# A change to a kernel

A Trainium2 kernel in Tile for eight cores. Each change is traced through the code before it is run; then its result is given, and at the end why.

## The inputs

From the reference program:

~~~python
kernel_name = 'mk_macaron_d1_jaxref_r8_72aaf0'
_drawn_inputs = setup_float32
def setup_float32(seed: int=0):
    np.random.seed(seed)
    _w = jnp.asarray
    def _L0_attn_setup():
        import jax, jax.numpy as jnp
        import numpy as np
        N_HEADS = 16
        ROPE_BASE = 10000.0
        def _rope(x):
            B, L, H, Dh = x.shape
            half = Dh // 2
            inv_freq = 1.0 / ROPE_BASE ** (jnp.arange(0, half, dtype=jnp.float32) / half)
            ang = jnp.arange(L, dtype=jnp.float32)[:, None] * inv_freq[None, :]
            cos = jnp.concatenate([jnp.cos(ang), jnp.cos(ang)], axis=-1).astype(x.dtype)
            sin = jnp.concatenate([jnp.sin(ang), jnp.sin(ang)], axis=-1).astype(x.dtype)
            cos = cos[None, :, None, :]
            sin = sin[None, :, None, :]
            x1, x2 = (x[..., :half], x[..., half:])
            rot = jnp.concatenate([-x2, x1], axis=-1)
            return x * cos + rot * sin
        key = jax.random.key(0)
        k1, k2, k3 = jax.random.split(key, 3)
        B, L, D = (2, 256, 128)
        x = jax.random.normal(k1, (B, L, D), dtype=jnp.float32)
        w_qkv = jax.random.normal(k2, (3 * D, D), dtype=jnp.float32) * D ** (-0.5)
        w_out = jax.random.normal(k3, (D, D), dtype=jnp.float32) * D ** (-0.5)
        return {'x': x, 'w_qkv': w_qkv, 'w_out': w_out}
    _L0_attn_in = _L0_attn_setup()
    def _L0_ffn_setup():
        import jax, jax.numpy as jnp
        import numpy as np
        B, S, D, E, F = (2, 256, 128, 14, 256)
        key = jax.random.key(0)
        k = jax.random.split(key, 4)
        h = jax.random.normal(k[0], (B, S, D), dtype=jnp.float32)
        router_w = jax.random.normal(k[1], (D, E), dtype=jnp.float32) * 0.02
        w1 = jax.random.uniform(k[2], (E, D, F), dtype=jnp.float32, minval=-1.0, maxval=1.0) * float(np.sqrt(6.0 / D))
        w2 = jax.random.uniform(k[3], (E, F, D), dtype=jnp.float32, minval=-1.0, maxval=1.0) * float(np.sqrt(6.0 / F))
        b1 = jnp.zeros((E, F), dtype=jnp.float32)
        b2 = jnp.zeros((E, D), dtype=jnp.float32)
        return {'h': h, 'router_w': router_w, 'w1': w1, 'b1': b1, 'w2': w2, 'b2': b2}
    _L0_ffn_in = _L0_ffn_setup()
    _d = {'L0_attn_x': _L0_attn_in['x'], 'L0_attn_w_qkv': _L0_attn_in['w_qkv'], 'L0_attn_w_out': _L0_attn_in['w_out'], 'L0_ffn_router_w': _L0_ffn_in['router_w'], 'L0_ffn_w1': _L0_ffn_in['w1'], 'L0_ffn_b1': _L0_ffn_in['b1'], 'L0_ffn_w2': _L0_ffn_in['w2'], 'L0_ffn_b2': _L0_ffn_in['b2']}
    _x0 = _d['L0_attn_x']
    _d['L0_attn_x'] = jax.random.normal(jax.random.fold_in(jax.random.key(0), 1), (4, 1024, 128), dtype=_x0.dtype)
    del _x0
    return _d
def setup_float32(seed=0):
    import zlib
    import numpy as np
    out = dict(_drawn_inputs(seed))
    spreads = {'L0_ffn_b1': (0.0, 0.711), 'L0_ffn_b2': (0.0, 0.684)}
    factors = {}
    for name, (base, spread) in spreads.items():
        noise = np.random.default_rng([zlib.crc32(name.encode()), seed]).standard_normal(out[name].shape)
        drawn = base * np.exp(spread * noise) if base else spread * noise
        out[name] = jnp.asarray(drawn.astype(out[name].dtype))
    for name, factor in factors.items():
        out[name] = (out[name] * factor).astype(out[name].dtype)
    return out
def setup_inputs():
    return {k: jnp.asarray(v).astype(jnp.bfloat16) for k, v in setup_float32(0).items()}
~~~

## The kernel

This version passes the check below.

~~~python
import numpy as np
import ml_dtypes
import concourse.tile as tile
from concourse import mybir
import concourse.bass as bass
from concourse.libnrt import (
    PhysicalAddress,
    get_dma_mask_from_physical,
    logical_to_physical_core_id,
)
BF = mybir.dt.bfloat16
F32 = mybir.dt.float32
U32 = mybir.dt.uint32
AF = mybir.ActivationFunctionType
OP = mybir.AluOpType
ENG = mybir.EngineType
NE = 14
SCALE = 8.0 ** -0.5
def input_shard_spec():
    return {"L0_attn_x": (("core_a", "core_b"), "hbm", None)}
def _tables():
    p = np.arange(128)
    d = p % 8
    inv = 1.0 / 10000.0 ** (np.arange(4, dtype=np.float32) / 4.0)
    ang = np.arange(1024, dtype=np.float32)[:, None] * inv[None, :].astype(np.float32)
    c, s = np.cos(ang), np.sin(ang)
    cos = c[:, d % 4].T
    sin = s[:, d % 4].T
    tab = np.zeros((2, 128, 1024), np.float32)
    for h in range(2):
        tab[h, :, :512] = cos[:, h * 512 : h * 512 + 512]
        tab[h, :, 512:] = sin[:, h * 512 : h * 512 + 512]
    cf = np.zeros((128, 160), np.float32)
    cf[:, :14] = np.arange(14)[None, :]
    for j in range(4):
        cf[:, 14 + j] = ((p % 32) // 8 == j).astype(np.float32)
    cf[:, 18:22] = -0.5
    cf[:, 22] = np.e
    cf[:, 32:160] = np.eye(128)
    cb = np.eye(128).astype(np.float32)
    sel = np.zeros((NE, NE, 128), np.float32)
    for e in range(NE):
        sel[e, e, :] = 1.0
    bf = ml_dtypes.bfloat16
    return tab.astype(bf), cf, cb.astype(bf), sel.astype(bf)
def kernel(tc, ins, outs):
    nc = tc.nc
    x_in, out = ins["L0_attn_x"], outs[0]
    tab_np, cf_np, cb_np, sel_np = _tables()
    tab_d = nc.inline_tensor(tab_np, name="rope_tab")
    cf_d = nc.inline_tensor(cf_np, name="const_f32")
    cb_d = nc.inline_tensor(cb_np, name="const_bf16")
    sel_d = nc.inline_tensor(sel_np, name="const_sel")
    pid = nc.sync.partition_id()
    with (
        tc.sbuf_pool(name="const", bufs=1) as cp,
        tc.sbuf_pool(name="work", bufs=2) as wp,
        tc.sbuf_pool(name="probs", bufs=6) as prp,
        tc.psum_pool(name="ps", bufs=1) as pp,
    ):
        x0 = cp.tile([128, 4, 128], BF, name="x0")
        nc.sync.dma_start(out=x0[:], in_=x_in[0].rearrange("(t p) d -> p t d", p=128))
        cf = cp.tile([128, 160], F32, name="cf")
        nc.scalar.dma_start(out=cf[:], in_=cf_d[:, :])
        cb = cp.tile([128, 128], BF, name="cb")
        nc.scalar.dma_start(out=cb[:], in_=cb_d[:, :])
        rw = cp.tile([128, NE], BF, name="rw")
        nc.scalar.dma_start(out=rw[:], in_=ins["L0_ffn_router_w"][:, :])
        sel = cp.tile([NE, NE, 128], BF, name="sel")
        nc.scalar.dma_start(out=sel[:], in_=sel_d[:, :, :])
        w1 = cp.tile([128, NE, 256], BF, name="w1")
        w1d = ins["L0_ffn_w1"][:, :, :].rearrange("e d f -> d e f")
        nc.sync.dma_start(out=w1[:, :7], in_=w1d[:, :7])
        nc.sync.dma_start(out=w1[:, 7:], in_=w1d[:, 7:])
        bias = cp.tile([NE, 384], BF, name="bias")
        nc.scalar.dma_start(out=bias[:, :256], in_=ins["L0_ffn_b1"][:, :])
        nc.scalar.dma_start(out=bias[:, 256:], in_=ins["L0_ffn_b2"][:, :])
        w2 = cp.tile([128, NE, 2, 128], BF, name="w2")
        w2d = ins["L0_ffn_w2"][:, :, :].rearrange("e (p c) d -> p e c d", c=2)
        nc.sync.dma_start(out=w2[:, :7], in_=w2d[:, :7])
        nc.sync.dma_start(out=w2[:, 7:], in_=w2d[:, 7:])
        wq = cp.tile([128, 4, 128], BF, name="wq")
        nc.scalar.dma_start(
            out=wq[:, :3], in_=ins["L0_attn_w_qkv"][:, :].rearrange("(c p) d -> p c d", p=128)
        )
        nc.scalar.dma_start(out=wq[:, 3], in_=ins["L0_attn_w_out"][:, :])
        tab = cp.tile([128, 1024], BF, name="tab")
        nc.sync.dma_start(
            out=tab[:], in_=tab_d[bass.ds(pid % 2, 1), :, :].rearrange("o p f -> p (o f)")
        )
        ident = cb[:]
        identf = cf[:, 32:160]
        iota = cf[:, :NE]
        neghalf = cf[:, 18:22]
        w1v = w1[:].rearrange("d e (f c) -> d e c f", c=2)
        b1v = bias[:, :256].rearrange("e (f c) -> e c f", c=2)
        b2v = bias[:, 256:]
        vaug = cp.tile([128, 8, 4, 4, 32], BF, name="vaug")
        vflat = vaug[:].rearrange("p k i (w jj) c -> p k (i w) jj c", jj=2)
        nc.vector.memset(vaug[:], 0.0)
        for jj in range(2):
            nc.vector.memset(vflat[:, :, :, jj, 16 * jj + 8 : 16 * jj + 9], 1.0)
        wT = cp.tile([128, 6, 128], BF, name="wT")
        def prep_weights():
            pw = pp.tile([128, 4, 128], BF, tag="o", name="pw")
            for c in range(4):
                nc.tensor.transpose(pw[:, c], wq[:, c], ident)
            nc.scalar.copy(wT[:, :4], pw[:])
            for c in range(2):
                src = wT[:, c].rearrange("p (h t u) -> p h t u", t=2, u=4)
                dst = wT[:, 4 + c].rearrange("p (h t u) -> p h t u", t=2, u=4)
                nc.gpsimd.tensor_scalar(dst[:, :, 0], src[:, :, 1], -1.0, 1.0, op0=OP.mult, op1=OP.mult)
                nc.gpsimd.tensor_copy(dst[:, :, 1], src[:, :, 0])
        def layernorm(xs, T):
            st = wp.tile([128, T, 6], F32, tag=f"st{T}", name="st")
            mv = wp.tile([128, T, 2], F32, tag=f"mv{T}", name="mv")
            for t in range(T):
                nc.vector.bn_stats(st[:, t], xs[:, t])
                nc.vector.bn_aggr(mv[:, t], st[:, t])
            ve = wp.tile([128, T], F32, tag=f"ve{T}", name="ve")
            nc.vector.tensor_scalar(ve[:], mv[:, :, 1], 1e-5, None, op0=OP.add)
            rs = wp.tile([128, T], F32, tag=f"rs{T}", name="rs")
            nc.gpsimd.tensor_tensor(rs[:], ve[:], neghalf[:, :T], op=OP.pow)
            h = wp.tile([128, T, 128], BF, tag=f"h{T}", name="h")
            for t in range(T):
                nc.vector.tensor_scalar(
                    h[:, t], xs[:, t], mv[:, t, 0:1], rs[:, t : t + 1], op0=OP.subtract, op1=OP.mult
                )
            return h
        def transposed(h, T, key):
            ps = pp.tile([128, T, 128], BF, tag="m", name="psT")
            for t in range(T):
                nc.tensor.transpose(ps[:, t], h[:, t], ident)
            hT = wp.tile([128, T * 128], BF, tag=f"hT{key}", name="hT")
            nc.vector.tensor_copy(hT[:], ps[:].rearrange("p t n -> p (t n)"))
            return hT
        def front(xs, T, use_act):
            n = T * 128
            h = layernorm(xs, T)
            yield
            hT = transposed(h, T, f"f{T}")
            lg = pp.tile([128, T, 16], F32, tag="m", name="lg")
            for t in range(T):
                nc.tensor.matmul(lg[:, t, :NE], hT[:, t * 128 : t * 128 + 128], rw[:], start=True, stop=True)
            ls = wp.tile([128, T, NE], F32, tag=f"ls{T}", name="ls")
            nc.vector.tensor_copy(ls[:], lg[:, :, :NE])
            yield
            mx = wp.tile([128, T, 8], F32, tag=f"mx{T}", name="mx")
            ix = wp.tile([128, T, 8], U32, tag=f"ix{T}", name="ix")
            oh = wp.tile([128, T, NE], BF, tag=f"oh{T}", name="oh")
            for t in range(T):
                nc.vector.max(mx[:, t], ls[:, t])
                nc.vector.max_index(ix[:, t], mx[:, t], ls[:, t])
            ixf = wp.tile([128, T], F32, tag=f"ixf{T}", name="ixf")
            nc.vector.tensor_copy(ixf[:], ix[:, :, 0])
            for t in range(T):
                nc.vector.tensor_scalar(oh[:, t], iota, ixf[:, t : t + 1], None, op0=OP.is_equal)
            po = pp.tile([NE, n], BF, tag="m", name="po")
            for t in range(T):
                nc.tensor.transpose(po[:, t * 128 : t * 128 + 128], oh[:, t], ident)
            ohT = wp.tile([NE, n], BF, tag=f"ohT{T}", name="ohT")
            nc.vector.tensor_copy(ohT[:], po[:])
            yield
            sh = wp.tile([128, T, NE], F32, tag=f"sh{T}", name="sh")
            nc.gpsimd.tensor_tensor(
                sh[:], ls[:], mx[:, :, 0:1].to_broadcast([128, T, NE]), op=OP.subtract
            )
            ex = wp.tile([128, T, NE], F32, tag=f"ex{T}", name="ex")
            if use_act:
                nc.scalar.activation(ex[:], sh[:], AF.Exp)
            else:
                nc.gpsimd.tensor_tensor(
                    ex[:], cf[:, 22:23].unsqueeze(1).to_broadcast([128, T, NE]), sh[:], op=OP.pow
                )
            return hT, ohT, ex
        def gate(ex, T):
            sm = wp.tile([128, T], F32, tag=f"sm{T}", name="sm")
            nc.vector.reduce_sum(sm[:], ex[:], axis=mybir.AxisListType.X)
            gw = wp.tile([128, T], F32, tag=f"gw{T}", name="gw")
            nc.vector.reciprocal(gw[:], sm[:])
            nc.vector.tensor_scalar(gw[:], gw[:], 0.5, None, op0=OP.mult)
            return gw
        def moe(xs, T, res, hT, ohT, gw_of, mode):
            n = T * 128
            M = wp.tile([128, NE, n], BF, tag=f"M{T}", name="M")
            xm = wp.tile([128, NE, n], BF, tag=f"xm{T}", name="xm")
            hid = pp.tile([128, 2, n], F32, tag="hid", name="hid")
            if mode == "dma":
                dr = tc.dram_tile([NE, n], BF)
                nc.sync.dma_start(out=dr[:, :], in_=ohT)
                nc.sync.dma_start(
                    out=M[:].rearrange("p e n -> p (e n)"),
                    in_=dr.rearrange("e n -> (e n)").unsqueeze(0).to_broadcast([128, NE * n]),
                )
                yield
            per = 1024 // n if mode == "pe" else 4
            for e0 in range(0, NE, per):
                es = range(e0, min(e0 + per, NE))
                ee = slice(e0, es[-1] + 1)
                hb = hT.unsqueeze(1).to_broadcast([128, len(es), n])
                if mode == "pe":
                    pm = pp.tile([128, per, n], F32, tag="S", name="pm", bufs=2)
                    for e in es:
                        nc.tensor.matmul(pm[:, e - e0], sel[:, e], ohT, start=True, stop=True)
                    nc.scalar.copy(M[:, ee], pm[:, : len(es)])
                nc.vector.tensor_tensor(xm[:, ee], M[:, ee], hb, op=OP.mult)
                for e in es:
                    for c in range(2):
                        nc.tensor.matmul(
                            hid[:, c], w1v[:, e, c], xm[:, e], start=(e == 0 and c == 0), stop=False,
                            skip_group_check=True,
                        )
                    if mode == "dma" and e % 2:
                        yield
            for c in range(2):
                nc.tensor.matmul(hid[:, c], b1v[:, c], ohT, start=False, stop=(c == 1), skip_group_check=True)
            yield
            g = wp.tile([128, 2, n], BF, tag=f"g{T}", name="g")
            nc.scalar.activation(g[:], hid[:], AF.Gelu)
            yield
            gm = wp.tile([128, NE, 2, n], BF, tag=f"gm{T}", name="gm")
            if T == 1:
                po2 = pp.tile([128, 128], F32, tag="o", name="po2")
            else:
                po2 = pp.tile([128, n], F32, tag="o", name="po2")
            for e0 in range(0, NE, 2):
                nc.vector.tensor_tensor(
                    gm[:, e0 : e0 + 2],
                    M[:, e0 : e0 + 2].unsqueeze(2).to_broadcast([128, 2, 2, n]),
                    g[:].unsqueeze(1).to_broadcast([128, 2, 2, n]),
                    op=OP.mult,
                )
                for e in (e0, e0 + 1):
                    for c in range(2):
                        first = e == 0 and c == 0
                        if T == 1:
                            nc.tensor.matmul(po2[:], gm[:, e, c], w2[:, e, c], start=first, stop=False)
                        else:
                            nc.tensor.matmul(po2[:], w2[:, e, c], gm[:, e, c], start=first, stop=False)
                yield
            if T == 1:
                nc.tensor.matmul(po2[:], ohT, b2v, start=False, stop=True)
                gw = gw_of()
                nc.vector.scalar_tensor_tensor(
                    res[:, 0], po2[:], gw[:, 0:1], xs[:, 0], op0=OP.mult, op1=OP.add
                )
                return
            nc.tensor.matmul(po2[:], b2v, ohT, start=False, stop=True)
            oT = wp.tile([128, n], BF, tag=f"oT{T}", name="oT")
            if mode == "pe":
                nc.scalar.copy(oT[:], po2[:])
            else:
                nc.vector.tensor_copy(oT[:], po2[:])
            pb = pp.tile([128, T, 128], BF, tag="m", name="pb")
            for t in range(T):
                nc.tensor.transpose(pb[:, t], oT[:, t * 128 : t * 128 + 128], ident)
            gw = gw_of()
            for t in range(T):
                nc.vector.scalar_tensor_tensor(
                    res[:, t], pb[:, t], gw[:, t : t + 1], xs[:, t], op0=OP.mult, op1=OP.add
                )
        def run(g):
            while True:
                try:
                    next(g)
                except StopIteration as s:
                    return s.value
        x1 = cp.tile([128, 4, 128], F32, name="x1")
        qm = cp.tile([128, 4, 512], BF, name="qm")
        kvo = [cp.tile([128, 512], BF, name=f"kvo{g}") for g in range(2)]
        kvr = [cp.tile([128, 512], BF, name=f"kvr{g}") for g in range(2)]
        def qkv(g):
            ts = slice(2 * g, 2 * g + 2)
            h2 = layernorm(x1[:, ts], 2)
            hT = transposed(h2, 2, "a")
            s = slice(g * 256, g * 256 + 256)
            cos, sin = tab[:, s], tab[:, 512 + g * 256 : 768 + g * 256]
            for c in (1, 0):
                pq = pp.tile([128, 2, 256], F32, tag="o" if c else "hid", name="pq")
                nc.tensor.matmul(pq[:, 0], wT[:, c], hT[:], start=True, stop=True)
                nc.tensor.matmul(pq[:, 1], wT[:, 4 + c], hT[:], start=True, stop=True)
                a = wp.tile([128, 256], F32, tag="ra", name="ra")
                b = wp.tile([128, 256], F32, tag="rb", name="rb")
                nc.vector.tensor_tensor(a[:], pq[:, 0], cos, op=OP.mult)
                nc.vector.tensor_tensor(b[:], pq[:, 1], sin, op=OP.mult)
                if c == 0:
                    q = wp.tile([128, 256], BF, tag="q", name="q")
                    nc.vector.tensor_tensor(q[:], a[:], b[:], op=OP.add)
                    for j in range(4):
                        nc.vector.tensor_scalar(
                            qm[:, j, s], q[:], cf[:, 14 + j : 15 + j], None, op0=OP.mult
                        )
                else:
                    nc.vector.tensor_tensor(kvo[g][:, :256], a[:], b[:], op=OP.add)
                    pv = pp.tile([128, 2, 128], F32, tag="m", name="pv")
                    for t in range(2):
                        nc.tensor.matmul(pv[:, t], hT[:, t * 128 : t * 128 + 128], wT[:, 2], start=True, stop=True)
                    nc.scalar.copy(kvo[g][:, 256:], pv[:].rearrange("p t d -> p (t d)"))
        def expand_v(src, slot):
            v = src[:, 256:].rearrange("p (t iw jj d) -> p t iw jj d", t=2, iw=8, jj=2)
            for jj in range(2):
                nc.gpsimd.tensor_copy(
                    vflat[:, 2 * slot : 2 * slot + 2, :, jj, 16 * jj : 16 * jj + 8], v[:, :, :, jj]
                )
        def phys(logical):
            return PhysicalAddress.from_phys(logical_to_physical_core_id(logical))
        def hop(arm, rank):
            base = arm.logical - arm.logical % 8
            dst = phys(base + rank)
            return dst, get_dma_mask_from_physical(arm.pa.phys, dst.phys)
        def exchange(g):
            with tc.collective(
                replica_groups=[list(range(8))], shared_outs=[kvr[g][:]], sems=1, stream=f"x{g}"
            ) as cc:
                (rs,) = cc.sems
                for arm in tc.SwitchCoreId([ENG.Pool], n=128):
                    dst, mask = hop(arm, arm.logical % 8 ^ 1)
                    cc.remote_dma(
                        kvr[g][:], kvo[g][:], remote_sem=rs, pid=dst.pnc, routing_id=dst.rid,
                        dma_engine_mask=mask,
                    )
                    cc.wait_inc(rs, mask.bit_count(), acquire=[kvr[g][:]])
        hT4, ohT4, ex4 = run(front(x0, 4, False))
        gws = []
        def gw4(g):
            if not gws:
                gws.append(gate(ex4, 4))
            return gws[0][:, 2 * g : 2 * g + 2]
        prep_weights()
        for g in range(2):
            s = slice(g * 256, g * 256 + 256)
            ts = slice(2 * g, 2 * g + 2)
            run(moe(x0[:, ts], 2, x1[:, ts], hT4[:, s], ohT4[:, s], lambda: gw4(g), "pe"))
            qkv(g)
            expand_v(kvo[g], 2 * g)
            exchange(g)
            expand_v(kvr[g], 2 * g + 1)
        x2 = cp.tile([128, 4, 128], F32, name="x2")
        xo = cp.tile([128, 4, 128], BF, name="xo")
        kts = []
        for g in range(2):
            for src in (kvo[g], kvr[g]):
                kts += [src[:, :128], src[:, 128:256]]
        def attend(t0, T):
            QB = T * 128
            nk = 512 // QB
            qs = slice(t0 * 128, t0 * 128 + QB)
            acc = pp.tile([128, 2, QB], F32, tag="acc", name="acc")
            first = [True] * 4
            pend = None
            def pv(pts, k0, j, last):
                for kk in range(nk):
                    for i in range(4):
                        r = slice(32 * i, 32 * i + 32)
                        nc.tensor.matmul(
                            acc[r, j // 2], vaug[:, k0 + kk, i, j], pts[i // 2][:, i % 2, kk],
                            start=first[i], stop=last and kk == nk - 1, skip_group_check=True,
                        )
                        first[i] = False
            for k0 in range(0, 8, nk):
                for j in range(4):
                    pts = []
                    for ih in range(2):
                        sp = pp.tile([128, 2, nk, QB], F32, tag="S", name="sp", bufs=2)
                        for kk in range(nk):
                            for i2 in range(2):
                                i = ih * 2 + i2
                                r = slice(32 * i, 32 * i + 32)
                                nc.tensor.matmul(
                                    sp[:, i2, kk], kts[k0 + kk][r], qm[r, j, qs], start=True, stop=True
                                )
                        pt = prp.tile([128, 2, nk, QB], BF, tag="pt", name="pt")
                        nc.scalar.activation(pt[:], sp[:], AF.Exp, scale=SCALE)
                        pts.append(pt)
                        if ih == 0 and pend:
                            pv(*pend, False)
                            pend = None
                        yield
                    pend = (pts, k0, j)
            pv(*pend, True)
            of = wp.tile([128, 2, QB], F32, tag=f"of{T}", name="of")
            nc.vector.tensor_copy(of[:], acc[:])
            yield
            for t in range(T):
                tt = t0 + t
                pt_ = pp.tile([128, 2, 128], F32, tag="m", name="ptT")
                for w in range(2):
                    nc.tensor.transpose(pt_[:, w], of[:, w, t * 128 : t * 128 + 128], identf)
                pt5 = pt_[:].rearrange("p w (i jj c) -> p w i jj c", i=4, jj=2)
                rc = wp.tile([128, 2, 8], F32, tag="rc", name="rc")
                nc.vector.reciprocal(rc[:], pt_[:].rearrange("p w (h c) -> p w h c", c=16)[:, :, :, 8])
                ot = wp.tile([128, 128], BF, tag="ot", name="ot")
                o5 = ot[:].rearrange("p (i w jj d) -> p i w jj d", i=4, w=2, jj=2)
                rc5 = rc[:].rearrange("p w (i jj) -> p w i jj", jj=2)
                for w in range(2):
                    nc.vector.tensor_tensor(
                        o5[:, :, w], pt5[:, w, :, :, :8],
                        rc5[:, w].unsqueeze(3).to_broadcast([128, 4, 2, 8]), op=OP.mult,
                    )
                pa = pp.tile([128, 128], BF, tag="m", name="pa")
                nc.tensor.transpose(pa[:], ot[:], ident)
                at = wp.tile([128, 128], BF, tag="at", name="at")
                nc.vector.tensor_copy(at[:], pa[:])
                pj = pp.tile([128, 128], F32, tag="m", name="pj")
                nc.tensor.matmul(pj[:], at[:], wT[:, 3], start=True, stop=True)
                nc.vector.tensor_tensor(x2[:, tt], pj[:], x1[:, tt], op=OP.add)
                yield
        def ffn2(t0, T, use_act, mode):
            ts = slice(t0, t0 + T)
            hT, ohT, ex = yield from front(x2[:, ts], T, use_act)
            yield
            yield from moe(x2[:, ts], T, xo[:, ts], hT[:], ohT[:], lambda: gate(ex, T), mode)
        def both(main, side):
            side = list(side)
            for _ in main:
                while side:
                    try:
                        next(side[0])
                        break
                    except StopIteration:
                        side.pop(0)
            return side
        run(attend(0, 2))
        rest = both(attend(2, 1), [ffn2(0, 2, True, "dma")])
        rest = both(attend(3, 1), rest + [ffn2(2, 1, True, "dma")])
        for g in rest:
            run(g)
        run(ffn2(3, 1, False, "pe"))
        allx = cp.tile([128, 8, 512], BF, name="allx")
        xof = xo[:].rearrange("p t d -> p (t d)")
        nc.gpsimd.tensor_copy(allx[:, 0], xof)
        with tc.collective(replica_groups=[list(range(8))], shared_outs=[allx[:]], sems=1, stream="gather") as cc:
            (rs,) = cc.sems
            base_masks = None
            for arm in tc.SwitchCoreId([ENG.Pool], n=128):
                rank = arm.logical % 8
                if rank != 0:
                    dst, mask = hop(arm, 0)
                    cc.remote_dma(
                        allx[:, rank], xof, remote_sem=rs, pid=dst.pnc, routing_id=dst.rid, dma_engine_mask=mask
                    )
                else:
                    cc.wait_entry_barrier(synchronizes=[])
                    base = arm.logical
                    tot = 0
                    for r in range(1, 8):
                        tot += get_dma_mask_from_physical(phys(base + r).phys, arm.pa.phys).bit_count()
                    cc.wait_inc(rs, tot, acquire=[allx[:]])
        outv = out[:, :, :].rearrange("b (h t p) d -> p (b h) t d", h=2, p=128)
        with tc.If(pid == 0):
            for r in range(8):
                nc.sync.dma_start(out=outv[:, r], in_=allx[:, r].rearrange("p (t d) -> p t d", t=4))
~~~

## The check

Each version is built for the chip and then run in the instruction-level simulator with its race detector on. The run must end, and the outputs must be finite and agree with the reference within bounds. A version can fail by a data race, a semaphore race, a deadlock, NaN or inf, wrong values, a read of memory that it has not written, or a refusal by the build. The simulator fills memory that was never written with NaN and refuses most reads of bytes that still belong to an earlier tile. Tile gives a tile its slot at its first write; tiles of one tag take their slots in the order in which the code first writes them, while other ready work may be reordered; a deadlock over slots is found when the kernel is built.

## Change 1, to the kernel above

~~~diff
--- before.py
+++ after.py
@@ -23,7 +23,9 @@
     d = p % 8
     inv = 1.0 / 10000.0 ** (np.arange(4, dtype=np.float32) / 4.0)
     ang = np.arange(1024, dtype=np.float32)[:, None] * inv[None, :].astype(np.float32)
-    c, s = np.cos(ang), np.sin(ang)
+    perm = (4 * np.arange(128)[None, :] + np.arange(4)[:, None]).reshape(-1)
+    perm = np.concatenate([perm, 512 + perm])
+    c, s = np.cos(ang)[perm], np.sin(ang)[perm]
     cos = c[:, d % 4].T
     sin = s[:, d % 4].T
     tab = np.zeros((2, 128, 1024), np.float32)
@@ -42,13 +44,13 @@
     for e in range(NE):
         sel[e, e, :] = 1.0
     bf = ml_dtypes.bfloat16
-    return tab.astype(bf), cf, cb.astype(bf), sel.astype(bf)
+    blob = np.concatenate([cf.view(bf), cb.astype(bf)], axis=1)
+    return tab.astype(bf), blob, sel.astype(bf)
 def kernel(tc, ins, outs):
     nc = tc.nc
     x_in, out = ins["L0_attn_x"], outs[0]
-    tab_np, cf_np, cb_np, sel_np = _tables()
+    tab_np, cb_np, sel_np = _tables()
     tab_d = nc.inline_tensor(tab_np, name="rope_tab")
-    cf_d = nc.inline_tensor(cf_np, name="const_f32")
     cb_d = nc.inline_tensor(cb_np, name="const_bf16")
     sel_d = nc.inline_tensor(sel_np, name="const_sel")
     pid = nc.sync.partition_id()
@@ -59,45 +61,49 @@
         tc.psum_pool(name="ps", bufs=1) as pp,
     ):
         x0 = cp.tile([128, 4, 128], BF, name="x0")
-        nc.sync.dma_start(out=x0[:], in_=x_in[0].rearrange("(t p) d -> p t d", p=128))
-        cf = cp.tile([128, 160], F32, name="cf")
-        nc.scalar.dma_start(out=cf[:], in_=cf_d[:, :])
-        cb = cp.tile([128, 128], BF, name="cb")
-        nc.scalar.dma_start(out=cb[:], in_=cb_d[:, :])
+        nc.sync.dma_start(out=x0[:], in_=x_in[0].rearrange("(p t) d -> p t d", t=4))
+        cblob = cp.tile([128, 448], BF, name="cblob")
+        nc.scalar.dma_start(out=cblob[:], in_=cb_d[:, :])
+        w1 = cp.tile([128, NE, 256], BF, name="w1")
+        nc.sync.dma_start(out=w1[:], in_=ins["L0_ffn_w1"][:, :, :].rearrange("e d f -> d e f"))
         rw = cp.tile([128, NE], BF, name="rw")
         nc.scalar.dma_start(out=rw[:], in_=ins["L0_ffn_router_w"][:, :])
         sel = cp.tile([NE, NE, 128], BF, name="sel")
         nc.scalar.dma_start(out=sel[:], in_=sel_d[:, :, :])
-        w1 = cp.tile([128, NE, 256], BF, name="w1")
-        w1d = ins["L0_ffn_w1"][:, :, :].rearrange("e d f -> d e f")
-        nc.sync.dma_start(out=w1[:, :7], in_=w1d[:, :7])
-        nc.sync.dma_start(out=w1[:, 7:], in_=w1d[:, 7:])
         bias = cp.tile([NE, 384], BF, name="bias")
-        nc.scalar.dma_start(out=bias[:, :256], in_=ins["L0_ffn_b1"][:, :])
-        nc.scalar.dma_start(out=bias[:, 256:], in_=ins["L0_ffn_b2"][:, :])
-        w2 = cp.tile([128, NE, 2, 128], BF, name="w2")
-        w2d = ins["L0_ffn_w2"][:, :, :].rearrange("e (p c) d -> p e c d", c=2)
-        nc.sync.dma_start(out=w2[:, :7], in_=w2d[:, :7])
-        nc.sync.dma_start(out=w2[:, 7:], in_=w2d[:, 7:])
+        nc.gpsimd.dma_start(out=bias[:, :256], in_=ins["L0_ffn_b1"][:, :])
+        nc.gpsimd.dma_start(out=bias[:, 256:], in_=ins["L0_ffn_b2"][:, :])
         wq = cp.tile([128, 4, 128], BF, name="wq")
         nc.scalar.dma_start(
             out=wq[:, :3], in_=ins["L0_attn_w_qkv"][:, :].rearrange("(c p) d -> p c d", p=128)
         )
         nc.scalar.dma_start(out=wq[:, 3], in_=ins["L0_attn_w_out"][:, :])
+        w2 = cp.tile([128, NE, 2, 128], BF, name="w2")
+        nc.sync.dma_start(
+            out=w2[:], in_=ins["L0_ffn_w2"][:, :, :].rearrange("e (p c) d -> p e c d", c=2)
+        )
         tab = cp.tile([128, 1024], BF, name="tab")
         nc.sync.dma_start(
             out=tab[:], in_=tab_d[bass.ds(pid % 2, 1), :, :].rearrange("o p f -> p (o f)")
         )
-        ident = cb[:]
+        cf = cblob[:, :320].bitcast(F32)
+        ident = cblob[:, 320:448]
         identf = cf[:, 32:160]
         iota = cf[:, :NE]
         neghalf = cf[:, 18:22]
         w1v = w1[:].rearrange("d e (f c) -> d e c f", c=2)
         b1v = bias[:, :256].rearrange("e (f c) -> e c f", c=2)
         b2v = bias[:, 256:]
+        warm = cp.tile([128, 512], BF, name="warm")
+        nc.vector.memset(warm[:], 0.0)
+        def keep_warm(k, tag="acc"):
+            for _ in range(k):
+                pz = pp.tile([128, 512], F32, tag=tag, name="pz")
+                nc.tensor.matmul(pz[:], warm[:, :128], warm[:], start=True, stop=True)
         vaug = cp.tile([128, 8, 4, 4, 32], BF, name="vaug")
         vflat = vaug[:].rearrange("p k i (w jj) c -> p k (i w) jj c", jj=2)
-        nc.vector.memset(vaug[:], 0.0)
+        nc.gpsimd.memset(vaug[:, :4], 0.0)
+        nc.vector.memset(vaug[:, 4:], 0.0)
         for jj in range(2):
             nc.vector.memset(vflat[:, :, :, jj, 16 * jj + 8 : 16 * jj + 9], 1.0)
         wT = cp.tile([128, 6, 128], BF, name="wT")
@@ -116,11 +122,13 @@
             mv = wp.tile([128, T, 2], F32, tag=f"mv{T}", name="mv")
             for t in range(T):
                 nc.vector.bn_stats(st[:, t], xs[:, t])
+            for t in range(T):
                 nc.vector.bn_aggr(mv[:, t], st[:, t])
             ve = wp.tile([128, T], F32, tag=f"ve{T}", name="ve")
             nc.vector.tensor_scalar(ve[:], mv[:, :, 1], 1e-5, None, op0=OP.add)
             rs = wp.tile([128, T], F32, tag=f"rs{T}", name="rs")
             nc.gpsimd.tensor_tensor(rs[:], ve[:], neghalf[:, :T], op=OP.pow)
+            yield
             h = wp.tile([128, T, 128], BF, tag=f"h{T}", name="h")
             for t in range(T):
                 nc.vector.tensor_scalar(
@@ -136,25 +144,27 @@
             return hT
         def front(xs, T, use_act):
             n = T * 128
-            h = layernorm(xs, T)
+            h = yield from layernorm(xs, T)
             yield
             hT = transposed(h, T, f"f{T}")
+            yield
             lg = pp.tile([128, T, 16], F32, tag="m", name="lg")
             for t in range(T):
                 nc.tensor.matmul(lg[:, t, :NE], hT[:, t * 128 : t * 128 + 128], rw[:], start=True, stop=True)
             ls = wp.tile([128, T, NE], F32, tag=f"ls{T}", name="ls")
             nc.vector.tensor_copy(ls[:], lg[:, :, :NE])
-            yield
             mx = wp.tile([128, T, 8], F32, tag=f"mx{T}", name="mx")
             ix = wp.tile([128, T, 8], U32, tag=f"ix{T}", name="ix")
             oh = wp.tile([128, T, NE], BF, tag=f"oh{T}", name="oh")
             for t in range(T):
                 nc.vector.max(mx[:, t], ls[:, t])
+            for t in range(T):
                 nc.vector.max_index(ix[:, t], mx[:, t], ls[:, t])
             ixf = wp.tile([128, T], F32, tag=f"ixf{T}", name="ixf")
             nc.vector.tensor_copy(ixf[:], ix[:, :, 0])
             for t in range(T):
                 nc.vector.tensor_scalar(oh[:, t], iota, ixf[:, t : t + 1], None, op0=OP.is_equal)
+            yield
             po = pp.tile([NE, n], BF, tag="m", name="po")
             for t in range(T):
                 nc.tensor.transpose(po[:, t * 128 : t * 128 + 128], oh[:, t], ident)
@@ -172,7 +182,7 @@
                 nc.gpsimd.tensor_tensor(
                     ex[:], cf[:, 22:23].unsqueeze(1).to_broadcast([128, T, NE]), sh[:], op=OP.pow
                 )
-            return hT, ohT, ex
+            return hT[:], ohT[:], ex
         def gate(ex, T):
             sm = wp.tile([128, T], F32, tag=f"sm{T}", name="sm")
             nc.vector.reduce_sum(sm[:], ex[:], axis=mybir.AxisListType.X)
@@ -180,81 +190,95 @@
             nc.vector.reciprocal(gw[:], sm[:])
             nc.vector.tensor_scalar(gw[:], gw[:], 0.5, None, op0=OP.mult)
             return gw
-        def moe(xs, T, res, hT, ohT, gw_of, mode):
+        def masks_by_dma(ohT, T):
             n = T * 128
             M = wp.tile([128, NE, n], BF, tag=f"M{T}", name="M")
+            dr = tc.dram_tile([NE, n], BF)
+            nc.sync.dma_start(out=dr[:, :], in_=ohT)
+            nc.sync.dma_start(
+                out=M[:].rearrange("p e n -> p (e n)"),
+                in_=dr.rearrange("e n -> (e n)").unsqueeze(0).to_broadcast([128, NE * n]),
+            )
+            return M
+        def moe_up(T, hT, ohT, M, hid_tag, per):
+            n = T * 128
             xm = wp.tile([128, NE, n], BF, tag=f"xm{T}", name="xm")
-            hid = pp.tile([128, 2, n], F32, tag="hid", name="hid")
-            if mode == "dma":
-                dr = tc.dram_tile([NE, n], BF)
-                nc.sync.dma_start(out=dr[:, :], in_=ohT)
-                nc.sync.dma_start(
-                    out=M[:].rearrange("p e n -> p (e n)"),
-                    in_=dr.rearrange("e n -> (e n)").unsqueeze(0).to_broadcast([128, NE * n]),
-                )
-                yield
-            per = 1024 // n if mode == "pe" else 4
-            for e0 in range(0, NE, per):
-                es = range(e0, min(e0 + per, NE))
-                ee = slice(e0, es[-1] + 1)
-                hb = hT.unsqueeze(1).to_broadcast([128, len(es), n])
-                if mode == "pe":
+            hid = pp.tile([128, 2, n], F32, tag=hid_tag, name="hid")
+            by_pe = M is None
+            if by_pe:
+                M = wp.tile([128, NE, n], BF, tag=f"M{T}", name="M")
+            chunks = [range(e0, min(e0 + per, NE)) for e0 in range(0, NE, per)]
+            def prepare(es):
+                ee = slice(es[0], es[-1] + 1)
+                if by_pe:
                     pm = pp.tile([128, per, n], F32, tag="S", name="pm", bufs=2)
                     for e in es:
-                        nc.tensor.matmul(pm[:, e - e0], sel[:, e], ohT, start=True, stop=True)
+                        nc.tensor.matmul(pm[:, e - es[0]], sel[:, e], ohT, start=True, stop=True)
                     nc.scalar.copy(M[:, ee], pm[:, : len(es)])
-                nc.vector.tensor_tensor(xm[:, ee], M[:, ee], hb, op=OP.mult)
+                nc.vector.tensor_tensor(
+                    xm[:, ee], M[:, ee], hT.unsqueeze(1).to_broadcast([128, len(es), n]), op=OP.mult
+                )
+            def up(es):
                 for e in es:
                     for c in range(2):
                         nc.tensor.matmul(
                             hid[:, c], w1v[:, e, c], xm[:, e], start=(e == 0 and c == 0), stop=False,
                             skip_group_check=True,
                         )
-                    if mode == "dma" and e % 2:
-                        yield
+            prepare(chunks[0])
+            for k in range(len(chunks)):
+                if k + 1 < len(chunks):
+                    prepare(chunks[k + 1])
+                up(chunks[k])
+                yield
             for c in range(2):
                 nc.tensor.matmul(hid[:, c], b1v[:, c], ohT, start=False, stop=(c == 1), skip_group_check=True)
-            yield
-            g = wp.tile([128, 2, n], BF, tag=f"g{T}", name="g")
+            return hid, M
+        def moe_gelu(hid, T):
+            g = wp.tile([128, 2, T * 128], BF, tag=f"g{T}", name="g")
             nc.scalar.activation(g[:], hid[:], AF.Gelu)
-            yield
+            return g
+        def moe_down(xs, T, res, ohT, ex, M, g, on_act):
+            n = T * 128
             gm = wp.tile([128, NE, 2, n], BF, tag=f"gm{T}", name="gm")
-            if T == 1:
-                po2 = pp.tile([128, 128], F32, tag="o", name="po2")
-            else:
-                po2 = pp.tile([128, n], F32, tag="o", name="po2")
-            for e0 in range(0, NE, 2):
+            po2 = pp.tile([128, n], F32, tag="o", name="po2")
+            step = 2 if T == 2 else 4
+            gw = None
+            for e0 in range(0, NE, step):
+                ne = min(step, NE - e0)
                 nc.vector.tensor_tensor(
-                    gm[:, e0 : e0 + 2],
-                    M[:, e0 : e0 + 2].unsqueeze(2).to_broadcast([128, 2, 2, n]),
-                    g[:].unsqueeze(1).to_broadcast([128, 2, 2, n]),
+                    gm[:, e0 : e0 + ne],
+                    M[:, e0 : e0 + ne].unsqueeze(2).to_broadcast([128, ne, 2, n]),
+                    g[:].unsqueeze(1).to_broadcast([128, ne, 2, n]),
                     op=OP.mult,
                 )
-                for e in (e0, e0 + 1):
+                for e in range(e0, e0 + ne):
                     for c in range(2):
                         first = e == 0 and c == 0
                         if T == 1:
                             nc.tensor.matmul(po2[:], gm[:, e, c], w2[:, e, c], start=first, stop=False)
                         else:
                             nc.tensor.matmul(po2[:], w2[:, e, c], gm[:, e, c], start=first, stop=False)
-                yield
+                if e0 + ne < NE:
+                    yield
+            gw = gate(ex, T)
             if T == 1:
                 nc.tensor.matmul(po2[:], ohT, b2v, start=False, stop=True)
-                gw = gw_of()
                 nc.vector.scalar_tensor_tensor(
                     res[:, 0], po2[:], gw[:, 0:1], xs[:, 0], op0=OP.mult, op1=OP.add
                 )
                 return
             nc.tensor.matmul(po2[:], b2v, ohT, start=False, stop=True)
+            yield
             oT = wp.tile([128, n], BF, tag=f"oT{T}", name="oT")
-            if mode == "pe":
+            if on_act:
                 nc.scalar.copy(oT[:], po2[:])
             else:
                 nc.vector.tensor_copy(oT[:], po2[:])
             pb = pp.tile([128, T, 128], BF, tag="m", name="pb")
             for t in range(T):
                 nc.tensor.transpose(pb[:, t], oT[:, t * 128 : t * 128 + 128], ident)
-            gw = gw_of()
+            yield
             for t in range(T):
                 nc.vector.scalar_tensor_tensor(
                     res[:, t], pb[:, t], gw[:, t : t + 1], xs[:, t], op0=OP.mult, op1=OP.add
@@ -271,12 +295,13 @@
         kvr = [cp.tile([128, 512], BF, name=f"kvr{g}") for g in range(2)]
         def qkv(g):
             ts = slice(2 * g, 2 * g + 2)
-            h2 = layernorm(x1[:, ts], 2)
+            h2 = yield from layernorm(x1[:, ts], 2)
             hT = transposed(h2, 2, "a")
+            yield
             s = slice(g * 256, g * 256 + 256)
             cos, sin = tab[:, s], tab[:, 512 + g * 256 : 768 + g * 256]
             for c in (1, 0):
-                pq = pp.tile([128, 2, 256], F32, tag="o" if c else "hid", name="pq")
+                pq = pp.tile([128, 2, 256], F32, tag="hid", name="pq")
                 nc.tensor.matmul(pq[:, 0], wT[:, c], hT[:], start=True, stop=True)
                 nc.tensor.matmul(pq[:, 1], wT[:, 4 + c], hT[:], start=True, stop=True)
                 a = wp.tile([128, 256], F32, tag="ra", name="ra")
@@ -296,6 +321,7 @@
                     for t in range(2):
                         nc.tensor.matmul(pv[:, t], hT[:, t * 128 : t * 128 + 128], wT[:, 2], start=True, stop=True)
                     nc.scalar.copy(kvo[g][:, 256:], pv[:].rearrange("p t d -> p (t d)"))
+                    yield
         def expand_v(src, slot):
             v = src[:, 256:].rearrange("p (t iw jj d) -> p t iw jj d", t=2, iw=8, jj=2)
             for jj in range(2):
@@ -320,21 +346,64 @@
                         dma_engine_mask=mask,
                     )
                     cc.wait_inc(rs, mask.bit_count(), acquire=[kvr[g][:]])
-        hT4, ohT4, ex4 = run(front(x0, 4, False))
-        gws = []
-        def gw4(g):
-            if not gws:
-                gws.append(gate(ex4, 4))
-            return gws[0][:, 2 * g : 2 * g + 2]
+        def both(main, side):
+            side = list(side)
+            for _ in main:
+                for g in list(side):
+                    try:
+                        next(g)
+                    except StopIteration:
+                        side.remove(g)
+            return side
+        def alternate(*gens):
+            both(gens[0], gens[1:])
+            for g in gens[1:]:
+                run(g)
+        class Result:
+            def __init__(self, g):
+                self.g, self.v = g, None
+            def __iter__(self):
+                self.v = yield from self.g
+        order = tc.manual_schedule(engines={ENG.PE, ENG.Activation, ENG.DVE})
+        order.__enter__()
+        ts = [slice(0, 2), slice(2, 4)]
+        keep_warm(8)
+        fr = [Result(front(x0[:, ts[g]], 2, True)) for g in range(2)]
+        f0, f1 = (iter(f) for f in fr)
+        next(f0)
+        next(f1)
+        next(f0)
+        next(f0)
+        keep_warm(2)
+        next(f1)
+        next(f0)
+        next(f1)
+        keep_warm(2)
+        next(f0)
+        next(f1)
+        run(f0)
+        next(f1)
+        run(f1)
         prep_weights()
-        for g in range(2):
-            s = slice(g * 256, g * 256 + 256)
-            ts = slice(2 * g, 2 * g + 2)
-            run(moe(x0[:, ts], 2, x1[:, ts], hT4[:, s], ohT4[:, s], lambda: gw4(g), "pe"))
-            qkv(g)
+        hT0, ohT0, ex0 = fr[0].v
+        hT1, ohT1, ex1 = fr[1].v
+        M1 = masks_by_dma(ohT1, 2)
+        hid0, M0 = run(moe_up(2, hT0, ohT0, None, "hid", 4))
+        g0 = moe_gelu(hid0, 2)
+        u1 = Result(moe_up(2, hT1, ohT1, M1, "acc", 4))
+        d0 = moe_down(x0[:, ts[0]], 2, x1[:, ts[0]], ohT0, ex0, M0, g0, True)
+        alternate(d0, iter(u1))
+        hid1, _ = u1.v
+        g1 = moe_gelu(hid1, 2)
+        def send(g):
+            yield from qkv(g)
             expand_v(kvo[g], 2 * g)
             exchange(g)
             expand_v(kvr[g], 2 * g + 1)
+        def second():
+            yield from moe_down(x0[:, ts[1]], 2, x1[:, ts[1]], ohT1, ex1, M1, g1, False)
+            yield from send(1)
+        side = both(send(0), [second()])
         x2 = cp.tile([128, 4, 128], F32, name="x2")
         xo = cp.tile([128, 4, 128], BF, name="xo")
         kts = []
@@ -372,11 +441,12 @@
                         pt = prp.tile([128, 2, nk, QB], BF, tag="pt", name="pt")
                         nc.scalar.activation(pt[:], sp[:], AF.Exp, scale=SCALE)
                         pts.append(pt)
-                        if ih == 0 and pend:
-                            pv(*pend, False)
-                            pend = None
-                        yield
+                        if ih == 0:
+                            yield
+                    if pend:
+                        pv(*pend, False)
                     pend = (pts, k0, j)
+                    yield
             pv(*pend, True)
             of = wp.tile([128, 2, QB], F32, tag=f"of{T}", name="of")
             nc.vector.tensor_copy(of[:], acc[:])
@@ -405,28 +475,41 @@
                 nc.tensor.matmul(pj[:], at[:], wT[:, 3], start=True, stop=True)
                 nc.vector.tensor_tensor(x2[:, tt], pj[:], x1[:, tt], op=OP.add)
                 yield
-        def ffn2(t0, T, use_act, mode):
-            ts = slice(t0, t0 + T)
-            hT, ohT, ex = yield from front(x2[:, ts], T, use_act)
-            yield
-            yield from moe(x2[:, ts], T, xo[:, ts], hT[:], ohT[:], lambda: gate(ex, T), mode)
-        def both(main, side):
-            side = list(side)
-            for _ in main:
-                while side:
-                    try:
-                        next(side[0])
-                        break
-                    except StopIteration:
-                        side.pop(0)
-            return side
-        run(attend(0, 2))
-        rest = both(attend(2, 1), [ffn2(0, 2, True, "dma")])
-        rest = both(attend(3, 1), rest + [ffn2(2, 1, True, "dma")])
-        for g in rest:
+        def ffn2_up(t0, T):
+            hT, ohT, ex = yield from front(x2[:, t0 : t0 + T], T, True)
+            M = masks_by_dma(ohT, T)
+            for _ in range(6):
+                yield
+            hid, _ = yield from moe_up(T, hT, ohT, M, "hid", 2 * (3 - T))
+            yield
+            return hid, M, ohT, ex
+        def ffn2_down(t0, T, hid, M, ohT, ex):
+            g = moe_gelu(hid, T)
+            yield
+            s = slice(t0, t0 + T)
+            yield from moe_down(x2[:, s], T, xo[:, s], ohT, ex, M, g, False)
+        def ffn2(t0, T):
+            hid, M, ohT, ex = yield from ffn2_up(t0, T)
+            yield from ffn2_down(t0, T, hid, M, ohT, ex)
+        def last():
+            hT, ohT, ex = yield from front(x2[:, 3:4], 1, False)
+            hid, M = yield from moe_up(1, hT, ohT, None, "acc", 8)
+            g = moe_gelu(hid, 1)
+            yield
+            yield from moe_down(x2[:, 3:4], 1, xo[:, 3:4], ohT, ex, M, g, False)
+        def chain(*gens):
+            for g in gens:
+                yield from g
+        side = both(attend(0, 2), side)
+        side = both(attend(2, 1), side + [ffn2(0, 2)])
+        mid = Result(ffn2_up(2, 1))
+        side = both(attend(3, 1), side + [iter(mid)])
+        for g in side:
             run(g)
-        run(ffn2(3, 1, False, "pe"))
+        alternate(last(), ffn2_down(2, 1, *mid.v))
+        order.__exit__(None, None, None)
         allx = cp.tile([128, 8, 512], BF, name="allx")
+        nc.gpsimd.memset(allx[:, 1:], 0.0)
         xof = xo[:].rearrange("p t d -> p (t d)")
         nc.gpsimd.tensor_copy(allx[:, 0], xof)
         with tc.collective(replica_groups=[list(range(8))], shared_outs=[allx[:]], sems=1, stream="gather") as cc:
@@ -446,7 +529,6 @@
                     for r in range(1, 8):
                         tot += get_dma_mask_from_physical(phys(base + r).phys, arm.pa.phys).bit_count()
                     cc.wait_inc(rs, tot, acquire=[allx[:]])
-        outv = out[:, :, :].rearrange("b (h t p) d -> p (b h) t d", h=2, p=128)
-        with tc.If(pid == 0):
-            for r in range(8):
-                nc.sync.dma_start(out=outv[:, r], in_=allx[:, r].rearrange("p (t d) -> p t d", t=4))
+        outv = out[:, :, :].rearrange("b (h p t) d -> p (b h) (t d)", h=2, t=4)
+        for r in range(8):
+            [nc.sync, nc.scalar][r % 2].dma_start(out=outv[:, r], in_=allx[:, r])
~~~

### Trace

1. The diff in order.
   - `_tables`: cos/sin rows permuted; cf and cb packed into one bf16 blob.
   - Loads: `x0` becomes `(p t)`; `cblob`, `w1`, `w2` and `bias` load differently.
   - `warm`/`keep_warm` use tag "acc"; the `vaug` memset is split over Pool and DVE.
   - `layernorm`, `front`, `moe_*` and `qkv` become generators; `pq` moves to "hid".
   - PE, Activation and DVE go under `tc.manual_schedule`, with interleaving by `both`/`alternate`.
   - `attend`: the place of `pv` and the yields.
   - `ffn2_up`, `ffn2_down`, `last`: tags "hid", "acc", "o", "m", "S".
   - `allx[:, 1:]` is zeroed; every core stores `out`, with a new layout.

2. Token order. Does RoPE still match? `x0` tile t, partition p holds token 4p+t. Column t*128+p of `hT` therefore needs angle 4p+t. `perm` flattened at t*128+p is 4p+t, and its second half adds 512, matching `h*512`. Examples: column 0 is token 0, column 129 is token 5, column 511 is token 511. The output view `(h p t) -> p (b h) (t d)` places t*128+d of partition p at token 4p+t. The attention has no causal mask, so key order does not matter. Values line up.

3. The blob. `cf.view(bf)` is (128, 320) and `cb` adds 128, giving 448, the tile width. The F32 bitcast covers bytes 0 to 1279, from the tile's start, so it is 4-byte aligned as the Trainium skill's SBUF page requires of an operand. Is any half-word a NaN in bf16? Small integers, -0.5 and 1.0 have zero low halves; float32 e is 0x402DF854, and 0xF854 is finite. Nothing is lost.

4. PSUM space. "S" is 4096 bytes times 2 slots, or 4 banks. "o", "m", "hid" and "acc" are at most 2048 bytes each: `pq` 2*256*4 = 2048, `pz` 512*4 = 2048. Eight banks in total. `pm` with per=8, n=128 is still 4096.

5. Slot order under the manual schedule: can a tile's first write come before the last reader of the earlier tile of its tag? In `front`, `psT`, `lg` and `po` are each consumed before the next yield. `pb` is not: its transposes come before a yield and its `scalar_tensor_tensor` after. That is dangerous if another generator writes "m" there. Three uses have T=2.
   - `d0`: its partner `u1` uses only "acc", with M1 supplied. No "m".
   - `second`: it takes three steps beside `send(0)`, which yields after the statistics, the transpose and the c=1 part. These are chunk steps 1 to 3. Its `pb` step is 8, beside attend yield 5. `attend(0,2)` writes "m" only after 32 yields. Safe.
   - `ffn2(0,2)`: traced next.

6. `attend(·,1)` has nk=4, so 2*4*2 = 16 yields, one after `of`, one after its tile: 18. `ffn2(0,2)` steps: 1–5 front, 6–11 the six idle yields, 12–18 the seven up chunks. So 18 steps pass with `attend(2,1)`. In `attend(3,1)`: tick 1 is step 19 (biases), tick 2 the Gelu releasing "hid", ticks 3–8 down chunks, tick 9 `b2v`, tick 10 `pb`, tick 11 the reads. `mid` at tick 10 is in its idle yields 6 to 11, with no "m"; `attend` at that point is in its score loop. So `pb` drains before "m" is wanted again. `mid` first writes "hid" at tick 12, ten ticks after its release. No cycle.

7. The tail. `mid` takes chunk yields 12–15, one at 16, and returns at 17 of 18, so `mid.v` is a full tuple. In `alternate(last(), ffn2_down(...))`, the down side holds "hid" until its Gelu at step 1 and writes "o" from step 2 to step 5. `last` reaches "o" at step 9. `last` puts hid in "acc", free after the last attend's `of` copy. SBUF T=1 tags see exactly two tiles, mid and last, against bufs=2.

8. Other tag holders. `hid0` on "hid" is read by `g0` before `send(0)` takes `pq`. `hid1` on "acc" is read by `g1` before `attend(0,2)`. The `pz` tiles finish earlier. The T=2 work tags get a third user only in `ffn2(0,2)`, after `d0` and `second` have emitted their last readers. `pt` holds two pending plus two current of six.

9. Are `kvo[1]`, `kvr[1]` and `vaug` written in code order before their readers? `attend(0,2)` has nk=2 and yields 8 times per k0; k0=4 starts after yield 16. `second` enters with 3 steps done, writes `x1` and starts `send(1)` at step 9, fills `kvo[1]` at 11, and does q, exchange and both `expand_v` calls at step 12, which is attend yield 9. So all of g=1 is emitted before k0=4. The pend flush also sees `vaug[:, 4:]` written. Queries `qm[..., 256:]` are read only by the later attends.

10. Accumulation. `pv` still runs once per (k0, j), only later; `first` is per quadrant. In `moe_up`, only e=0, c=0 starts; c=1 shares the bank and finds cleared bits, so it overwrites, as the Trainium skill's PSUM page states. `prepare` of the next chunk ahead of `up` touches S and `xm` only, and two S slots suffice. The interleaved groups are in different banks ("acc"/"o", "hid"/"o").

11. Operands. Pool touches `vaug`, `wT`, `sh`, `ex`, `rs` and `allx` among others, all SBUF. `warm` is set before the first matmul, and `pz` is read by nobody. `Result.__iter__` stores the return value even when `run` later meets an exhausted generator. `hT[:]` and `ohT[:]` are returned as APs, while `front` itself slices the tiles. Chunks of T=1 down are 4, 4, 4, 2, a total of 14.

12. The final gather. On rank 0, can the new zeroing overwrite or race with arriving slots? The memset precedes the collective, and `allx` is in `shared_outs`; rank 0 waits on the entry barrier, then on `rs` with `acquire=[allx[:]]`. The stores follow the collective. On ranks 1–7 the stores read slot 0 and zeros, all written, so no NaN. Their `out` holds partial data. The passing version stored nothing there, so only core 0's copy can have been compared. Whether `out` is one buffer per core is not printed; were it shared, eight writers would race. The full-shape view on every core and the zeroing fit a private copy.

13. Weighing: no slot cycle, unwritten read or index error came out. The riskiest access is `pb` held over a yield, closed by the idle `for _ in range(6): yield`. The residue is the unconditional store and the order of the memset against remote writes, the latter closed by `shared_outs=[allx[:]]`. The forecast is a pass.

Verdict before the run: it passes the check (chance of passing: 77 in 100).

### Result

The version passed the check.

## Why change 1 passed

A near version deadlocked:

~~~text
concourse.bass_interp.DeadlockException: Deadlock detected!
Tile pq_449 (needed by I-450, InstMatmult from kernel.py::305) is waiting for a slot of tag 'o' of pool 'ps' (bufs=1); all of that tag's slots are held by po2_430.
If the tiles on a line above must be live at the same time, raise bufs= for their tag or give some of them another tag.
Core 0, ins I-451, InstMatmult from kernel.py::306 deadlocked waiting for instruction I-450, InstMatmult from kernel.py::305 to start in instruction I-451
Core 0, ins I-454, InstTensorTensor from kernel.py::309 deadlocked waiting for instruction I-451, InstMatmult from kernel.py::306 to complete in instruction I-454
[cut]
~~~

From that version to this one:

~~~diff
--- before.py
+++ after.py
@@ -302,5 +302,5 @@
             cos, sin = tab[:, s], tab[:, 512 + g * 256 : 768 + g * 256]
             for c in (1, 0):
-                pq = pp.tile([128, 2, 256], F32, tag="o", name="pq")
+                pq = pp.tile([128, 2, 256], F32, tag="hid", name="pq")
                 nc.tensor.matmul(pq[:, 0], wT[:, c], hT[:], start=True, stop=True)
                 nc.tensor.matmul(pq[:, 1], wT[:, 4 + c], hT[:], start=True, stop=True)
~~~

The place most easily broken is `both(send(0), [second()])`. On its first tick `second()` enters `moe_down` and opens `po2` on tag "o", a single-slot tag. That tile takes matmuls until its seventh step and is read by the `oT` copy in its eighth. `send(0)` meanwhile reaches `pq` on its third step, when only two chunks of `po2` have been issued. PE, Activation and DVE are under `tc.manual_schedule`, so the later `po2` matmuls stay behind `pq` on PE.

The line that keeps this right is `pq = pp.tile([128, 2, 256], F32, tag="hid", name="pq")`. "hid" is free by then, because `g0 = moe_gelu(hid0, 2)` came earlier and `hid1` lies on "acc". Each `pq` is also read at once by the two multiplies that follow.

The near version put `pq` on "o". Its message says `pq_449` waits for a slot of tag 'o' held by `po2_430`; by the code this is the `pq` of `send(0)` against the `po2` of `second()`, the only `po2` still open when a `pq` is first written. The slot frees only after work that is queued behind the waiting matmul. The rule comes from the message and from the code. The original kernel used "o" for c=1 safely, because `run(moe(...))` finished before `qkv(g)` began.

On a chip. No chip run of this version is shown, and a pass in the simulator leaves that open.

The trace in hindsight. The outcome was right, but the step ranked as deciding, 5 to 6 on `pb`, is not the place the near run broke. Step 8 holds part of the real reason ("read by `g0` before `send(0)` takes `pq`"); no step sets `pq` against the `po2` that `second()` holds on "o".

Step 8 is false in "The T=2 work tags get a third user only in `ffn2(0,2)`". The layernorm tags such as `st2` and `h2` get their third user in `send(0)`, their fourth in `send(1)` and their fifth in `ffn2(0,2)`. It does no harm: both fronts were fully issued before `send(0)` began, and `send(0)` had ended before `ffn2(0,2)` began.

Three smaller statements are false too, without effect on the verdict. Step 1 says that `front` and `moe_*` become generators: `front` and `moe` already were, and `moe_gelu` is a plain function. Step 3 gives the F32 bitcast bytes 0 to 1279; 320 bf16 elements are 640 bytes, so it covers bytes 0 to 639. Step 10 says that `prepare` touches S and `xm` only; when M is None it also writes `M[:, ee]`, in a slice that `up` does not read.

The pass settles, for this checker, step 12's doubts about the store on every core and the zeroing of `allx`. Step 12 rested on unprinted facts about `out`.

To carry over. When run-to-completion stages become interleaved generators in a fixed engine order, list for each single-slot PSUM tag the tile still open at every yield, and check that no partner generator first writes that tag before the tile's last reader is issued.
